# A change to a kernel

A Trainium2 kernel in Tile for eight cores. Each change is traced through the code before it is run; then its result is given, and at the end why.

## The inputs

From the reference program:

~~~python
kernel_name = 'mk_early_fusion_d1_tok_img1024_r4_2694e1'
~~~

The reference program's inputs, by name, type and shape, before any split over the cores:

~~~text
x: bfloat16 [8, 128, 128, 3]
txt: bfloat16 [8, 128, 256]
L0_tok_W: bfloat16 [768, 256]
L0_attn_Wq: bfloat16 [256, 256]
L0_attn_gq: bfloat16 [256]
L0_attn_bq: bfloat16 [256]
L0_attn_Wk: bfloat16 [256, 256]
L0_attn_gk: bfloat16 [256]
L0_attn_bk: bfloat16 [256]
L0_attn_Wv: bfloat16 [256, 256]
L0_attn_gv: bfloat16 [256]
L0_attn_bv: bfloat16 [256]
L0_attn_Wp: bfloat16 [256, 256]
L0_attn_bp: bfloat16 [256]
L0_ffn_W_fc: bfloat16 [1024, 256]
L0_ffn_ln_w: bfloat16 [1024]
L0_ffn_ln_b: bfloat16 [1024]
L0_ffn_W_proj: bfloat16 [256, 1024]
~~~

## The kernel

This version passes the check below.

~~~python
import contextlib
from concourse import mybir, masks
from concourse.replica_groups import (
    PhysicalAddress,
    get_dma_mask_from_physical,
    logical_to_physical_core_id,
)
BF = mybir.dt.bfloat16
F32 = mybir.dt.float32
ALU = mybir.AluOpType
ACT = mybir.ActivationFunctionType
AX = mybir.AxisListType
ET = mybir.EngineType
B = ("core_a", "core_b", "hbm")
NH = 1024
P = 96
def input_shard_spec():
    return {
        "x": (B, None, None, None),
        "txt": (B, None, None),
        "L0_ffn_W_fc": (B, None),
        "L0_ffn_W_proj": (None, B),
        "L0_ffn_ln_w": (B,),
        "L0_ffn_ln_b": (B,),
    }
def rank_address(arm, r):
    phys = logical_to_physical_core_id(arm.logical - arm.logical % 8 + r, arm.node_id_4)
    return PhysicalAddress.from_phys(phys, node_id=arm.node_id_4)
def kernel(tc, ins, outs):
    nc = tc.nc
    out = outs[0]
    V, S, G, T, SP = nc.vector, nc.scalar, nc.gpsimd, nc.tensor, nc.sync
    with contextlib.ExitStack() as es:
        sb = es.enter_context(tc.sbuf_pool(name="sb", bufs=1))
        tp = es.enter_context(tc.psum_pool(name="tp", bufs=2))
        mm = es.enter_context(tc.psum_pool(name="mm", bufs=2))
        big = es.enter_context(tc.psum_pool(name="big", bufs=3))
        st = es.enter_context(tc.psum_pool(name="st", bufs=1))
        es.enter_context(tc.manual_schedule(engines={ET.PE, ET.Activation, ET.DVE, ET.Pool, ET.SP}))
        x_sb = sb.tile([128, 512], BF, name="x_sb")
        wt = sb.tile([112, 8, 256], BF, name="wt")
        hA = sb.tile([P, 256], BF, name="hA")
        hB = sb.tile([P, 256], BF, name="hB")
        wn = sb.tile([128, 4, 2, 256], BF, name="wn")
        wfc = sb.tile([128, 256], BF, name="wfc")
        wpj = sb.tile([128, 2, 128], BF, name="wpj")
        vl = sb.tile([32, 128], BF, name="vl")
        vb = sb.tile([32, 128], BF, name="vb")
        bp = sb.tile([P, 256], BF, name="bp")
        junk = sb.tile([128, 256], BF, name="junk")
        eps = sb.tile([128, 1], F32, name="eps")
        V.memset(junk[:], 0.0)
        V.memset(eps[:], 1e-5)
        scr = sb.tile([128, 1], F32, name="scr")
        S.activation(scr[:], eps[:], ACT.Abs_reciprocal_sqrt)
        V.memset(x_sb[:, 0:64], 0.0)
        V.memset(x_sb[:, 448:512], 0.0)
        V.memset(wt[0:16], 0.0)
        V.memset(vl[:], 0.0)
        V.memset(vb[:], 0.0)
        SP.dma_start(out=x_sb[:, 64:448], in_=ins["x"][0].rearrange("p w c -> p (w c)"))
        SP.dma_start(out=wt[16:112], in_=ins["L0_tok_W"].rearrange("(g p) h -> p g h", g=8))
        SP.dma_start(out=hB[:], in_=ins["txt"][0, 32:128])
        SP.dma_start(out=hA[64:96], in_=ins["txt"][0, 0:32])
        SP.dma_start(out=wfc[:], in_=ins["L0_ffn_W_fc"][:, :])
        SP.dma_start(out=wpj[:], in_=ins["L0_ffn_W_proj"].rearrange("(k p) h -> p k h", p=128))
        for i, n in enumerate("qkv"):
            SP.dma_start(out=wn[:, i], in_=ins["L0_attn_W" + n].rearrange("(k p) d -> p k d", p=128))
        SP.dma_start(out=wn[:, 3], in_=ins["L0_attn_Wp"].rearrange("(k p) d -> p k d", p=128))
        SP.dma_start(out=bp[:], in_=ins["L0_attn_bp"].rearrange("(o d) -> o d", o=1).broadcast_to([P, 256]))
        for i, n in enumerate(("ffn_ln_w", "ffn_ln_b")):
            SP.dma_start(out=vl[i:i + 1], in_=ins["L0_" + n].rearrange("(k p) -> k p", p=128))
        for i, n in enumerate(("gq", "gk", "gv", "bq", "bk", "bv")):
            SP.dma_start(out=vb[2 * i:2 * i + 2], in_=ins["L0_attn_" + n].rearrange("(k p) -> k p", p=128))
        ident = sb.tile([128, 128], BF, name="ident")
        masks.make_identity(nc, ident[:])
        stt = st.tile([128, 512], F32, name="st")
        def warm(n):
            for _ in range(n):
                T.matmul(stt[:, 256:512], junk[:, 0:128], junk[:], start=True, stop=True)
        perm = sb.tile([128, 2, 8, 8], BF, name="perm")
        V.tensor_copy(perm[:], ident[:].rearrange("p (i g t) -> p t g i", g=8, t=2))
        xT = sb.tile([128, 9 * 64], BF, name="xT")
        V.memset(xT[:, 512:576], 0.0)
        ones_f = sb.tile([128, 128], F32, name="ones_f")
        V.memset(ones_f[:], 1.0)
        ones_b = sb.tile([128, 1], BF, name="ones_b")
        V.memset(ones_b[:], 1.0)
        flo = sb.tile([128, 1], F32, name="flo")
        V.memset(flo[:], 0.5e-6 / 8)
        mhalf = sb.tile([128, 6], F32, name="mhalf")
        V.memset(mhalf[:], -0.5)
        gs = sb.tile([128, 8, 2], F32, name="gs")
        bsv = sb.tile([128, 9, 2, 3], F32, name="bsv")
        bs = sb.tile([128, 9, 4, 3], F32, name="bs")
        bl = sb.tile([128, 4, 3], F32, name="bl")
        blv = sb.tile([128, 2, 3], F32, name="blv")
        G.memset(blv[:, :, 0], 1.0)
        G.memset(bl[:, :, 0], 1.0)
        G.memset(bl[:, 2, 0:1], 192.0)
        for t, j in ((bsv, 2), (bs, 4)):
            G.memset(t[:, 8], 0.0)
            G.memset(t[:, 8, :, 2], 8e-5)
        G.memset(bs[:, 8, 2, 2:3], 8 * 192e-5)
        wg = sb.tile([128, 8, 518], BF, name="wg")
        fg = [sb.tile([P, 7, 256], BF, name="fg%d" % c) for c in range(2)]
        cc_es = contextlib.ExitStack()
        cc = cc_es.enter_context(tc.collective(
            replica_groups=[list(range(8))],
            shared_outs=[gs[:], bsv[:, 0:8], bs[:, 0:8], wg[:], fg[0][:], fg[1][:]], sems=7))
        g = sb.tile([128, 8, 2, P + 1], BF, name="g")
        G.memset(g[:, :, :, P:P + 1], 1.0)
        qT = sb.tile([128, 518], BF, name="qT")
        G.memset(qT[:, 512:518], 1.0)
        bmask = sb.tile([128, 2, 128], BF, name="bmask")
        G.memset(bmask[:], 0.25)
        bm3 = bmask[:].rearrange("p a (j e) -> p a j e", e=16)
        G.affine_select(out=bm3, in_=bm3, pattern=[[0, 2], [-16, 8], [0, 16]], compare_op=ALU.is_ge, fill=0.0,
                        base=0, channel_multiplier=1)
        G.affine_select(out=bm3, in_=bm3, pattern=[[0, 2], [16, 8], [0, 16]], compare_op=ALU.is_ge, fill=0.0,
                        base=15, channel_multiplier=-1)
        xnT = sb.tile([128, 2, 2 * P], BF, name="xnT")
        s6 = sb.tile([P, 4, 6], F32, name="s6")
        mv = sb.tile([P, 4, 2], F32, name="mv")
        rs = sb.tile([P, 4], F32, name="rs")
        xn = sb.tile([P, 4, 256], BF, name="xn")
        def ln_rstd(i):
            S.activation(rs[:, i:i + 1], mv[:, i, 1:2], ACT.Abs_reciprocal_sqrt, bias=eps[:P])
        def ln_apply(src, i):
            V.tensor_scalar(xn[:, i], src, mv[:, i, 0:1], rs[:, i:i + 1], op0=ALU.subtract, op1=ALU.mult)
        def ln_T(p, i):
            for k in range(2):
                T.transpose(p[:, k], xn[:, i, k * 128:(k + 1) * 128], ident[:P, :P])
        warm(9)
        for t in range(2):
            p = tp.tile([128, 8, 64], F32, name="tp")
            pv = p[:].rearrange("c g (i j) -> c g i j", j=8)
            for j in range(8):
                c0 = 64 + 48 * j - (16, 64)[t]
                T.matmul(pv[:, :, :, j], x_sb[:, c0:c0 + 128], perm[:, t], start=True, stop=True)
            sl = slice(64 * t, 64 * t + 64)
            for h in range(2):
                (V.tensor_copy if t == 0 else S.copy)(
                    xT[sl, 256 * h:256 * h + 256], p[sl, 4 * h:4 * h + 4].rearrange("c g k -> c (g k)"))
        warm(3)
        hp = mm.tile([P, 256], F32, name="mm")
        for gi in range(8):
            T.matmul(hp[:], xT[0:112, gi * 64:gi * 64 + P], wt[:, gi], start=(gi == 0), stop=(gi == 7))
        V.bn_stats(s6[:, 1], hB[:])
        V.bn_aggr(mv[:, 1], s6[:, 1])
        ln_rstd(1)
        ln_apply(hB[:], 1)
        V.bn_stats(s6[64:96, 0], hA[64:96])
        pB = mm.tile([128, 2, P], BF, name="mm")
        ln_T(pB, 1)
        gl = sb.tile([128, 2], F32, name="gl")
        ab = sb.tile([128, 256], BF, name="ab")
        S.activation(ab[:], wfc[:], ACT.Abs, accum_out=gl[:, 0:1])
        S.activation(ab[:], wpj[:].rearrange("p k h -> p (k h)"), ACT.Abs, accum_out=gl[:, 1:2])
        cc.remote_dma_broadcast_einops(gs[:], gl[:], remote_sem=cc.sems[0], repeat="R p f -> S p R f")
        cc.wait_inc(cc.sems[0], 16, acquire=[gs[:]])
        wT = sb.tile([128, 4, 2, 256], BF, name="wT")
        def w_T(w, pool, name, copy):
            p = pool.tile([128, 2, 256], BF, name=name)
            for k in range(2):
                for eb in range(2):
                    T.transpose(p[:, k, eb * 128:(eb + 1) * 128],
                                wn[:, w, eb, k * 128:(k + 1) * 128], ident[:])
            return lambda: copy(wT[:, w], p[:])
        ev_q = w_T(0, tp, "tp", S.copy)
        ev_k = w_T(1, tp, "tp", S.copy)
        ev_v = w_T(2, big, "big", V.tensor_copy)
        qkv = [None] * 3
        for w in (2, 0, 1):
            qkv[w] = big.tile([128, 2, 2 * P], F32, name="big")
        bst = sb.tile([128, 5, 6], F32, name="bst")
        def qkv_mm(w, eb, c):
            for k in range(2):
                T.matmul(qkv[w][:, eb, c * P:(c + 1) * P], wT[:, w, k, eb * 128:(eb + 1) * 128],
                         xnT[:, k, c * P:(c + 1) * P], start=(k == 0), stop=(k == 1))
        V.bn_stats(s6[0:64, 0], hp[0:64])
        V.bn_aggr(mv[:, 0], s6[:, 0])
        S.copy(hA[0:64], hp[0:64])
        ln_rstd(0)
        ev_q()
        V.tensor_copy(xnT[:, :, P:2 * P], pB[:])
        ln_apply(hA[:], 0)
        ev_v()
        pA = mm.tile([128, 2, P], BF, name="mm")
        T.matmul(stt[:, 0:16], ones_f[:], gs[:].rearrange("p r f -> p (r f)"), start=True, stop=True)
        ln_T(pA, 0)
        ev_p = w_T(3, tp, "tp", S.copy)
        V.tensor_copy(xnT[:, :, 0:P], pA[:])
        th = sb.tile([128, 2, 8], F32, name="th")
        tpos = sb.tile([128, 2], F32, name="tpos")
        for i in range(2):
            S.activation(th[:, i], stt[:, 0:16].rearrange("p (r f) -> p f r", f=2)[:, i], ACT.Identity,
                         scale=0.5 / (256 * NH), bias=flo[:], accum_out=tpos[:, i:i + 1])
        ev_k()
        ev_p()
        for w, c in ((2, 1), (0, 1), (2, 0), (0, 0), (1, 1), (1, 0)):
            for eb in range(2):
                qkv_mm(w, eb, c)
        qn = sb.tile([128, 2, 256], BF, name="qn")
        qb = sb.tile([128, 2, 256], BF, name="qb")
        ws = (wfc[:], wpj[:].rearrange("p k h -> p (k h)"))
        qa = sb.tile([128, 256], BF, name="qa")
        def q_lo(i):
            V.tensor_scalar(qb[:, i], ws[i], -1.0, tpos[:, i:i + 1], op0=ALU.mult, op1=ALU.is_gt)
        q_lo(0)
        V.tensor_scalar(qa[:], ws[0], tpos[:, 0:1], None, op0=ALU.is_gt)
        q_lo(1)
        G.tensor_sub(qn[:, 0], qa[:], qb[:, 0])
        sq = sb.tile([128, 2, 2 * P], BF, name="sq")
        S.activation(sq[:, 0], qkv[1][:, 0], ACT.Identity, scale=1.0 / 192, accum_out=bl[:, 2, 1:2])
        S.activation(sq[:, 1], qkv[1][:, 0], ACT.Square, scale=-1.0, bias=bl[:, 2, 1:2],
                     accum_out=bl[:, 2, 2:3])
        for eb in range(2):
            V.bn_stats(bst[:, eb], qkv[2][:, eb])
        for eb in range(2):
            V.bn_aggr(blv[:, eb, 1:3], bst[:, eb])
        cc.remote_dma_broadcast_einops(bsv[:, 0:8].rearrange("p r e t -> p r (e t)"),
                                       blv[:].rearrange("p e t -> p (e t)"), remote_sem=cc.sems[6],
                                       repeat="R p f -> S p R f")
        cc.wait_inc(cc.sems[6], 16, acquire=[bsv[:, 0:8]])
        locs = ((0, 0, 0), (0, 1, 1), (1, 1, 3))
        for n, (w, eb, j) in enumerate(locs):
            V.bn_stats(bst[:, 2 + n], qkv[w][:, eb])
        for n, (w, eb, j) in enumerate(locs):
            V.bn_aggr(bl[:, j, 1:3], bst[:, 2 + n])
        cc.remote_dma_broadcast_einops(bs[:, 0:8].rearrange("p r e t -> p r (e t)"),
                                       bl[:].rearrange("p e t -> p (e t)"), remote_sem=cc.sems[1],
                                       repeat="R p f -> S p R f")
        cc.wait_inc(cc.sems[1], 16, acquire=[bs[:, 0:8]])
        qp = [tp.tile([128, 2, 128], BF, name="tp")]
        def q_T(i):
            for k in range(2):
                T.transpose(qp[i][:, k], qn[:, i, k * 128:(k + 1) * 128], ident[:])
        q_T(0)
        S.copy(qT[:, 0:256], qp[0][:].rearrange("p a b -> p (a b)"))
        py = []
        def residual(h):
            py.append(mm.tile([P, 256], F32, name="mm"))
            T.matmul(py[-1][:], ident[:P, :P], h[:], start=True, stop=False)
            T.matmul(py[-1][:], ident[:P, :P], bp[:], start=False, stop=False)
        residual(hA)
        vp = mm.tile([128, 2, 32], BF, name="mm")
        for i, t in enumerate((vl, vb)):
            T.transpose(vp[:, i], t[:], ident[:32, :32])
        lnv = sb.tile([128, 1], F32, name="lnv")
        lnvb = sb.tile([128, 2], BF, name="lnvb")
        gm = sb.tile([128, 2, 6], F32, name="gm")
        b4 = sb.tile([128, 6], F32, name="b4")
        S.activation(b4[:], vp[:, 1, 6:12], ACT.Copy, scale=4.0, bias=-4.0)
        S.mul(gm[:, 0], vp[:, 1, 0:6], 4.0)
        S.mul(gm[:, 1], vp[:, 1, 0:6], -4.0)
        S.mul(lnv[:], vp[:, 0, 0:1], NH ** 0.5)
        S.mul(lnvb[:, 0:1], vp[:, 0, 0:1], NH ** 0.5)
        S.copy(lnvb[:, 1:2], vp[:, 0, 1:2])
        S.activation(scr[:], eps[:], ACT.Sigmoid)
        qp.append(tp.tile([128, 2, 128], BF, name="tp"))
        ag = sb.tile([128, 6, 2], F32, name="ag")
        nm = sb.tile([128, 6], F32, name="nm")
        br = sb.tile([128, 6], F32, name="br")
        sc = sb.tile([128, 6], F32, name="sc")
        bi = sb.tile([128, 6], F32, name="bi")
        def aggr(*js):
            for j in js:
                V.bn_aggr(ag[:, j], bsv[:, :, j - 4] if j >= 4 else bs[:, :, j])
            js = slice(js[0], js[-1] + 1, 2)
            G.tensor_tensor(br[:, js], ag[:, js, 1], mhalf[:, js], op=ALU.pow)
        def means(j0, j1, st):
            V.tensor_mul(nm[:, j0:j1:st], ag[:, j0:j1:st, 0], gm[:, 1, j0:j1:st])
        def coef(j):
            js = slice(j, j + 1)
            V.scalar_tensor_tensor(bi[:, js], nm[:, js], br[:, js], b4[:, js], op0=ALU.mult, op1=ALU.add)
            V.tensor_mul(sc[:, js], gm[:, 0, js], br[:, js])
        qpT = sb.tile([128, 256], BF, name="qpT")
        pub = stt[:, 80:84]
        qps = qp[1][:].rearrange("p a b -> p (a b)")
        aggr(4)
        aggr(5)
        V.scalar_tensor_tensor(qn[:, 1], ws[1], tpos[:, 1:2], qb[:, 1], op0=ALU.is_gt, op1=ALU.subtract)
        means(4, 6, 1)
        warm(8)
        q_T(1)
        residual(hB)
        aggr(0)
        coef(4)
        aggr(2)
        V.tensor_copy(qpT[:], qps)
        coef(5)
        means(0, 4, 2)
        aggr(1, 3)
        for k in range(2):
            T.matmul(pub[:, 2 * k:2 * k + 2], qpT[:, k * 128:(k + 1) * 128], lnvb[:], start=True, stop=True)
        coef(0)
        V.tensor_scalar(qT[:, 256:512], qps, lnv[:], None, op0=ALU.mult)
        V.tensor_copy(qT[:, 513:517], pub[:])
        cc.remote_dma_broadcast_einops(wg[:], qT[:], remote_sem=cc.sems[2], repeat="R p f -> S p R f")
        cc.wait_inc(cc.sems[2], 16, acquire=[wg[:]])
        means(1, 4, 2)
        vT = sb.tile([128, 2, 2 * P], BF, name="vT")
        qs = sb.tile([128, 2, 2 * P], BF, name="qs")
        ks = sb.tile([128, 2, 2 * P], BF, name="ks")
        vs = sb.tile([P, 2, 2, 128], BF, name="vs")
        vv = sb.tile([128, 2, 128], BF, name="vv")
        M = sb.tile([128, 2, 256], BF, name="M")
        qk = sb.tile([128, 2, 2 * P], BF, name="qk")
        def sig(d, w, eb):
            j = 2 * w + eb
            S.activation(d[:, eb], qkv[w][:, eb], ACT.Sigmoid, bias=bi[:, j:j + 1], scale=sc[:, j:j + 1])
        pt = [tp.tile([P, 2, 128], BF, name="tp") for _ in range(2)]
        pm = []
        for eb in range(2):
            sig(vT, 2, eb)
            for c in range(2):
                T.transpose(pt[eb][:, c], vT[:, eb, c * P:(c + 1) * P], ident[:])
            V.tensor_copy(vs[:, eb], pt[eb][:])
            coef(2 - eb)
        for eb in range(2):
            sig(qs, 0, eb)
            if eb == 0:
                sig(ks, 1, eb)
        pvv = (stt[:, 0:128], big.tile([128, 128], F32, name="big")[:])
        for eb in range(2):
            for c in range(2):
                T.matmul(pvv[eb], vs[:, eb, c], vs[:, eb, c], start=(c == 0), stop=(c == 1))
            V.tensor_mul(vv[:, eb], pvv[eb], bmask[:, eb])
            if eb == 0:
                coef(3)
                sig(ks, 1, 1)
        V.tensor_mul(qk[:, 0], qs[:, 0], ks[:, 0])
        for eb in range(2):
            pm.append(tp.tile([128, 256], F32, name="tp"))
            T.matmul(pm[eb][:], vv[:, eb], wT[:, 3, eb], start=True, stop=True)
        V.tensor_copy(M[:, 0], pm[0][:])
        V.tensor_mul(qk[:, 1], qs[:, 1], ks[:, 1])
        S.copy(M[:, 1], pm[1][:])
        for c in range(2):
            for eb in range(2):
                T.matmul(py[c][:], qk[:, eb, c * P:(c + 1) * P], M[:, eb], start=False, stop=(eb == 1))
        x2T = sb.tile([128, 2, 2 * P], BF, name="x2T")
        ubf = sb.tile([128, 4], F32, name="ubf")
        ubc = sb.tile([128, 4], BF, name="ubc")
        V.bn_stats(s6[:, 2], py[0][:])
        V.bn_aggr(mv[:, 2], s6[:, 2])
        ln_rstd(2)
        V.bn_stats(s6[:, 3], py[1][:])
        V.bn_aggr(mv[:, 3], s6[:, 3])
        ln_rstd(3)
        S.activation(scr[:], eps[:], ACT.Gelu)
        warm(7)
        ln_apply(py[0][:], 2)
        V.tensor_reduce(ubf[:], wg[:, :, 513:517].rearrange("p r f -> p f r"), axis=AX.X, op=ALU.add)
        G.tensor_copy(ubc[:], ubf[:])
        seen = sb.tile([128, 4], F32, name="seen")
        for i, t in enumerate((gs[:, 0, 0:1], bsv[:, 0, 0, 0:1], bs[:, 0, 0, 0:1], wg[:, 0, 0:1])):
            G.tensor_copy(seen[:, i:i + 1], t)
        p2 = [tp.tile([128, 2, P], BF, name="tp") for _ in range(2)]
        ln_T(p2[0], 2)
        def half(k):
            ks_ = slice(128 * k, 128 * k + 128)
            V.tensor_scalar(xn[:, 3, ks_], py[1][:, ks_], mv[:, 3, 0:1], rs[:, 3:4], op0=ALU.subtract, op1=ALU.mult)
        half(0)
        V.tensor_copy(x2T[:, :, 0:P], p2[0][:])
        half(1)
        junk2 = sb.tile([P, P], BF, name="junk2")
        s2 = sb.tile([P, 2], F32, name="s2")
        pg = []
        pu = stt[:].rearrange("p (f a b) -> p f a b", f=2, b=128)
        def rows():
            for f in range(2):
                for k in range(2):
                    T.matmul(pu[:, f, k], ubc[:, 2 * k + f:2 * k + f + 1].broadcast_to([128, 128]), ident[:],
                             start=True, stop=True)
        def ffn1(c, j4):
            cs = slice(c * P, (c + 1) * P)
            if True:
                pf = big.tile([128, 4, P], F32, name="big")
                for i in range(4):
                    for k in range(2):
                        T.matmul(pf[:, i], wg[:, 4 * j4 + i, k * 128:(k + 1) * 128], x2T[:, k, cs],
                                 start=(k == 0), stop=(k == 1))
                js = slice(4 * j4, 4 * j4 + 4)
                S.activation(g[:, js, c, 0:P], pf[:], ACT.Gelu)
        ss = []
        def ffn_stats(c):
            ss.append(big.tile([P, P + 1], F32, name="big"))
            for j in range(8):
                T.matmul(ss[c][:], g[:, j, c, 0:P], g[:, j, c], start=(j == 0), stop=(j == 7))
        def ffn2(c, js, h=None):
            hs = slice(None) if h is None else slice(128 * h, 128 * h + 128)
            if js[0] == 0:
                pg.append(mm.tile([P, 256], F32, name="mm") if h else tp.tile([P, 256], F32, name="tp"))
            for j in js:
                T.matmul(pg[-1][:, hs], g[:, j, c, 0:P], wg[:, j, 256:512][:, hs], start=(j == 0),
                         stop=(c == 1 and j == 7))
        mu = sb.tile([P, 2, 256], BF, name="mu")
        mg = sb.tile([P, 2], F32, name="mg")
        vg = sb.tile([P, 2], F32, name="vg")
        rg = sb.tile([P, 2], F32, name="rg")
        f2 = [sb.tile([P, 256], BF, name="f2%d" % c) for c in range(2)]
        def ffn_var(c):
            c1 = slice(c, c + 1)
            s1 = ss[c][:, P:P + 1]
            V.tensor_scalar(mg[:, c1], s1, -1.0 / NH, None, op0=ALU.mult)
            V.scalar_tensor_tensor(junk2[:], ss[c][:, 0:P], NH * 1e-5, ident[:P, :P], op0=ALU.add, op1=ALU.mult,
                                   accum_out=s2[:, c1])
            V.tensor_scalar(vg[:, c1], s1, mg[:, c1], None, op0=ALU.mult)
            V.tensor_scalar(vg[:, c1], s2[:, c1], vg[:, c1], NH * 1e-5, op0=ALU.add, op1=ALU.max)
            G.tensor_tensor(rg[:, c1], vg[:, c1], mhalf[:P, c1], op=ALU.pow)
        def ffn_mean(c):
            S.activation(mu[:, c], ub[:P, 0:256], ACT.Copy, scale=mg[:, c:c + 1])
        def ffn_center(c, hs=slice(None)):
            T.matmul(pg[-1][:, hs], ident[:P, :P], mu[:, c, hs], start=False, stop=(c == 0))
        def ffn_out(c, p, hs=slice(None)):
            V.scalar_tensor_tensor(f2[c][:, hs], p[:, hs], rg[:, c:c + 1], hb[:, c, hs], op0=ALU.mult, op1=ALU.add)
        def send():
            o = [out[:, c * P:(c + 1) * P, :].rearrange("r p f -> p r f") for c in range(2)]
            for arm in tc.SwitchCoreId([ET.Pool, ET.SP], n=128):
                me = arm.logical % 8
                to = rank_address(arm, 0)
                if me:
                    mask = get_dma_mask_from_physical(arm.pa.phys, to.phys)
                    for c in range(2):
                        cc.remote_dma(fg[c][:, me - 1], f2[c][:], remote_sem=cc.sems[3 + c], pid=to.pnc,
                                      routing_id=to.rid, dma_engine_mask=mask,
                                      local_sem=None if c else cc.sems[5])
                    cc.wait_inc(cc.sems[5], bin(mask).count("1"), acquire_for_writing=[f2[0][:]],
                                block_collective=True)
                else:
                    n = sum(bin(get_dma_mask_from_physical(rank_address(arm, r).phys, to.phys)).count("1")
                            for r in range(1, 8))
                    for c in range(2):
                        SP.dma_start(out=o[c][:, 0], in_=f2[c][:])
                    for c in range(2):
                        cc.wait_inc(cc.sems[3 + c], n, acquire=[fg[c][:]])
                        SP.dma_start(out=o[c][:, 1:8], in_=fg[c][:])
        ub = sb.tile([128, 512], BF, name="ub")
        hb = sb.tile([P, 2, 256], F32, name="hb")
        rows()
        ffn1(0, 0)
        ln_T(p2[1], 3)
        V.tensor_copy(x2T[:, :, P:2 * P], p2[1][:])
        V.tensor_copy(ub[:], stt[:])
        for c in range(2):
            V.tensor_add(hb[:, c], py[c][:], ub[:P, 256:512])
        ffn1(0, 1)
        ffn1(1, 0)
        ffn1(1, 1)
        ffn_stats(0)
        ffn2(0, range(3))
        ffn_stats(1)
        ffn2(0, range(3, 8))
        ffn_var(0)
        ffn_mean(0)
        ffn_var(1)
        ffn_mean(1)
        ffn_center(0)
        ffn_out(0, pg[0])
        for h in range(2):
            hs = slice(128 * h, 128 * h + 128)
            ffn2(1, range(7), h)
            ffn_center(1, hs)
            ffn2(1, range(7, 8), h)
            ffn_out(1, pg[-1], hs)
        send()
        cc_es.close()
~~~

## The check

Each version is built for the chip and then run in the instruction-level simulator with its race detector on. The run must end, and the outputs must be finite and agree with the reference within bounds. A version can fail by a data race, a semaphore race, a deadlock, NaN or inf, wrong values, a read of memory that it has not written, or a refusal by the build. The simulator fills memory that was never written with NaN and refuses most reads of bytes that still belong to an earlier tile. Tile gives a tile its slot at its first write; tiles of one tag take their slots in the order in which the code first writes them, while other ready work may be reordered; a deadlock over slots is found when the kernel is built.

## Change 1, to the kernel above

~~~diff
--- before.py
+++ after.py
@@ -296,10 +296,6 @@
             T.matmul(pub[:, 2 * k:2 * k + 2], qpT[:, k * 128:(k + 1) * 128], lnvb[:], start=True, stop=True)
         coef(0)
         V.tensor_scalar(qT[:, 256:512], qps, lnv[:], None, op0=ALU.mult)
-        V.tensor_copy(qT[:, 513:517], pub[:])
-        cc.remote_dma_broadcast_einops(wg[:], qT[:], remote_sem=cc.sems[2], repeat="R p f -> S p R f")
-        cc.wait_inc(cc.sems[2], 16, acquire=[wg[:]])
-        means(1, 4, 2)
         vT = sb.tile([128, 2, 2 * P], BF, name="vT")
         qs = sb.tile([128, 2, 2 * P], BF, name="qs")
         ks = sb.tile([128, 2, 2 * P], BF, name="ks")
@@ -310,14 +306,23 @@
         def sig(d, w, eb):
             j = 2 * w + eb
             S.activation(d[:, eb], qkv[w][:, eb], ACT.Sigmoid, bias=bi[:, j:j + 1], scale=sc[:, j:j + 1])
-        pt = [tp.tile([P, 2, 128], BF, name="tp") for _ in range(2)]
+        pt = [tp.tile([P, 2, 128], BF, name="tp")]
         pm = []
         for eb in range(2):
             sig(vT, 2, eb)
+            if eb:
+                pt.append(big.tile([P, 2, 128], BF, name="big"))
             for c in range(2):
                 T.transpose(pt[eb][:, c], vT[:, eb, c * P:(c + 1) * P], ident[:])
             V.tensor_copy(vs[:, eb], pt[eb][:])
-            coef(2 - eb)
+            if eb == 0:
+                V.tensor_copy(qT[:, 513:517], pub[:])
+                cc.remote_dma_broadcast_einops(wg[:], qT[:], remote_sem=cc.sems[2], repeat="R p f -> S p R f")
+                cc.wait_inc(cc.sems[2], 16, acquire=[wg[:]])
+                coef(2)
+                means(1, 4, 2)
+            else:
+                coef(1)
         for eb in range(2):
             sig(qs, 0, eb)
             if eb == 0:
@@ -327,10 +332,9 @@
             for c in range(2):
                 T.matmul(pvv[eb], vs[:, eb, c], vs[:, eb, c], start=(c == 0), stop=(c == 1))
             V.tensor_mul(vv[:, eb], pvv[eb], bmask[:, eb])
-            if eb == 0:
-                coef(3)
-                sig(ks, 1, 1)
-        V.tensor_mul(qk[:, 0], qs[:, 0], ks[:, 0])
+        coef(3)
+        sig(ks, 1, 1)
+        G.tensor_mul(qk[:, 0], qs[:, 0], ks[:, 0])
         for eb in range(2):
             pm.append(tp.tile([128, 256], F32, name="tp"))
             T.matmul(pm[eb][:], vv[:, eb], wT[:, 3, eb], start=True, stop=True)
@@ -399,16 +403,17 @@
         mu = sb.tile([P, 2, 256], BF, name="mu")
         mg = sb.tile([P, 2], F32, name="mg")
         vg = sb.tile([P, 2], F32, name="vg")
+        sq1 = sb.tile([P, 2], F32, name="sq1")
         rg = sb.tile([P, 2], F32, name="rg")
         f2 = [sb.tile([P, 256], BF, name="f2%d" % c) for c in range(2)]
         def ffn_var(c):
             c1 = slice(c, c + 1)
             s1 = ss[c][:, P:P + 1]
-            V.tensor_scalar(mg[:, c1], s1, -1.0 / NH, None, op0=ALU.mult)
+            S.activation(sq1[:, c1], s1, ACT.Square, scale=NH ** -0.5)
             V.scalar_tensor_tensor(junk2[:], ss[c][:, 0:P], NH * 1e-5, ident[:P, :P], op0=ALU.add, op1=ALU.mult,
                                    accum_out=s2[:, c1])
-            V.tensor_scalar(vg[:, c1], s1, mg[:, c1], None, op0=ALU.mult)
-            V.tensor_scalar(vg[:, c1], s2[:, c1], vg[:, c1], NH * 1e-5, op0=ALU.add, op1=ALU.max)
+            V.tensor_scalar(mg[:, c1], s1, -1.0 / NH, None, op0=ALU.mult)
+            V.tensor_scalar(vg[:, c1], s2[:, c1], sq1[:, c1], NH * 1e-5, op0=ALU.subtract, op1=ALU.max)
             G.tensor_tensor(rg[:, c1], vg[:, c1], mhalf[:P, c1], op=ALU.pow)
         def ffn_mean(c):
             S.activation(mu[:, c], ub[:P, 0:256], ACT.Copy, scale=mg[:, c:c + 1])
~~~

### Trace

1. The diff, hunk by hunk.
 - Hunk 1 removes the copy `qT[:, 513:517] <- pub`, the `wg` broadcast with its wait on `cc.sems[2]`, and `means(1, 4, 2)`.
 - Hunk 2 makes `pt` one `tp` tile plus one `big` tile allocated at `eb == 1`. It puts the removed four lines in the `eb == 0` trip after `vs[:, 0]`, around `coef(2)`; `coef(1)` stays in the second trip.
 - Hunk 3 moves `coef(3)` and `sig(ks, 1, 1)` behind both `vv` products, and moves the `qk[:, 0]` product from Vector to GpSimd.
 - Hunk 4 adds `sq1` [96, 2] F32, computes s1²/NH by `ACT.Square` on Scalar, moves `mg` after the accumulating op, and makes the variance a subtraction.

2. Does `pub` survive until its later copy? `pub = stt[:, 80:84]`. It is written by the two `T.matmul(pub[:, 2 * k:2 * k + 2], ...)`. The next write to `stt` is `pvv[0] = stt[:, 0:128]`, which covers columns 80 to 83. In program order the copy stands in the `eb == 0` trip of the `vT` loop, while `T.matmul(pvv[eb], ...)` stands two loops later. The `warm(8)` writes to columns 256:512 come before `pub`. Tile therefore records copy-before-matmul as a write-after-read on `stt`, and the copy reads the intended values.

3. Is `qT` complete when the broadcast reads it? Columns 0:256 come from `S.copy(qT[:, 0:256], ...)`, 256:512 from the Vector `tensor_scalar` still in place, 512:518 from the `G.memset` to 1.0, and 513:517 from the moved copy directly before the broadcast. All 518 columns are written. Nothing writes `qT` afterwards.

4. Semaphore `cc.sems[2]`: one broadcast and one `wait_inc(..., 16, acquire=[wg[:]])`, both moved together. The order over the collectives is still sems 0, 6, 1, 2, the same on every core, then 3 to 5. The first readers of `wg` are `V.tensor_reduce(ubf...)`, the `seen` copy and `ffn1`, all later. Can a core wait before sending? The send needs `qT` and, in program order, only `vs[:, 0]`; neither needs a peer's `wg`. The count is met by every core's send.

5. Coefficients, tested for reads before writes. `means(0, 4, 2)` gives `nm` columns 0 and 2; `means(1, 4, 2)` gives 1 and 3, from `ag` filled by `aggr(1, 3)`.
 - `coef(2)` now precedes `means(1, 4, 2)` but needs only `nm[2]`, from the earlier call.
 - `coef(1)` is in trip `eb == 1`, after `means(1, 4, 2)`.
 - `coef(3)` is later still.
 - `sig(qs,0,0)` uses j=0, done before the loop; `sig(ks,1,0)` uses j=2; `sig(qs,0,1)` uses j=1; `sig(ks,1,1)` uses j=3, directly after `coef(3)`.
 Every bias and scale column exists under its name before its read.

6. Slots of `tp` (2). From `qp[0]`, the order of first writes is qp[0], qp[1], pt[0], pm[0], pm[1], p2[0], p2[1], pg[0].
 - pt[0] takes the slot of qp[0], whose last reader is the `S.copy` into `qT`.
 - pm[0] takes that of qp[1], last read by `V.tensor_scalar(qT[:, 256:512], qps, ...)`, before the loop.
 - pm[1] takes that of pt[0], last read by the `vs[:, 0]` copy.
 - p2[0] and p2[1] follow `M[:, 0]` and `M[:, 1]`.
 Each release stands ahead of the dependent write.

7. Slots of `big` (3). The `ev_v` transpose takes A, qkv[2] B, qkv[0] C, and qkv[1] A again after `ev_v()`.
 - pt[1] needs a free slot: B frees after `sig(vT, 2, 1)`, the last read of qkv[2], which is on the line before the allocation and which the transposes need anyway.
 - pvv[1] needs C, freed after `sig(qs, 0, 1)`, or B, freed after the `vs[:, 1]` copy.
 - The first `pf` needs A, freed after `sig(ks, 1, 1)`, or another slot already free.
 Could the wait for C close a cycle? The Scalar queue is sig(vT,0), sig(vT,1), sig(qs,0), sig(ks,0), sig(qs,1). Those need coef(2) and coef(1), and both precede `vv[:, 0]` on Vector. Vector waits for pt[0], pt[1], pvv[0], pvv[1] in TensorE's own order. No edge points backwards.

8. Moving `sig(ks, 1, 1)` behind `vv[:, 1]`: Vector runs vv[0], vv[1], coef(3); Scalar then runs sig(ks,1,1); Vector's `qk[:, 1]` follows `M[:, 0]`. pm[0] needs only vv[0] and `wT[:, 3]`. The first `pf` wants qkv[1]'s slot only after these, and sig(ks,1,1) needs no later TensorE work. No cycle.

9. PSUM content. pt[1] is a 2-byte tile of 512 bytes in a 2 KiB bank, written by two transposes of even unit-step runs. The Trainium skill's PSUM page says such elements land at their own addresses. The tag already held a BF tile from `w_T(2, big, ...)`. pvv[1] begins with `start=(c == 0)`, so stale bits there are cleared. pvv[0]'s group has `stt` to itself.

10. `G.tensor_mul(qk[:, 0], qs[:, 0], ks[:, 0])`: three SBUF bf16 operands, so the GpSimd ban on PSUM is not touched. If Pool sits behind the sems[2] wait, the product is only delayed: no core's send depends on it. The `py` matmuls get their order after it from Tile's read-after-write.

11. `ffn_var` arithmetic. With scale 1/32, Square gives s1²/1024 = s1²/NH. `s2` is the diagonal plus NH·1e-5. `tensor_scalar` with `op0=ALU.subtract` computes input minus scalar, the sense `ln_apply` uses with the mean, so vg = s2 − s1²/NH, then the max. The old form was s2 + s1·(−s1/NH): the same value. `mg` is still written before `ffn_mean(c)` and no longer feeds `vg`.

12. `sq1` operands: a Scalar read of PSUM [96, 1] F32 and a write to SBUF F32, both legal. Column c is written before the Vector read of column c. The new name differs from `sq`. The tile's growth is a few bytes.

13. Does the Scalar read of `ss[c]` collide with Vector's reads of the same bank? The PSUM page counts reads against reads as a collision. Tile serialises any same-bank pair on two engines within one tensor, and both accesses are to the one tile `ss[c]`. As to a cycle: Square(0) waits for TensorE only; `ffn_mean(0)` waits for Vector's mg[0]; Vector's vg[0] waits for Square(0), which is earlier on Scalar. Square(1) follows ffn_mean(0), and Vector's part for c=1 comes after its part for c=0. It closes.

14. Weighing. No fault was found. The riskiest access is the delayed read of `pub` in the bank that `pvv[0]` overwrites, closed by the copy standing ahead of `T.matmul(pvv[eb], ...)` in the same tracked tile. Next is pt[1] in `big`, closed by `sig(vT, 2, 1)` releasing qkv[2]. The forecast is that the version passes.

Verdict before the run: it passes the check (chance of passing: 90 in 100).

### Result

The version passed the check.

## Why change 1 passed

A near version deadlocked:

~~~text
concourse.bass_interp.DeadlockException: Deadlock detected!
Tile mm_394 (needed by I-395, InstMatmult from kernel.py::244) is waiting for a slot of tag 'mm' (without tag= or offset=, a tile's tag is its name) of pool 'mm' (bufs=2); all of that tag's slots are held by mm_354, mm_357.
If the tiles on a line above must be live at the same time, raise bufs= for their tag or give some of them another tag.
Core 0, ins I-396, InstMatmult from kernel.py::245 deadlocked waiting for instruction I-395, InstMatmult from kernel.py::244 to start in instruction I-396
[cut]
~~~

From that version to this one:

~~~diff
--- before.py
+++ after.py
@@ -245,6 +245,5 @@
             T.matmul(py[-1][:], ident[:P, :P], bp[:], start=False, stop=False)
         residual(hA)
-        vpt = mm.tile([128, 320], BF, name="mm")
-        vp = vpt[:, 256:320].rearrange("p (i f) -> p i f", i=2)
+        vp = mm.tile([128, 2, 32], BF, name="mm")
         for i, t in enumerate((vl, vb)):
             T.transpose(vp[:, i], t[:], ident[:32, :32])
@@ -308,11 +307,13 @@
             j = 2 * w + eb
             S.activation(d[:, eb], qkv[w][:, eb], ACT.Sigmoid, bias=bi[:, j:j + 1], scale=sc[:, j:j + 1])
-        pt = (tp.tile([P, 2, 128], BF, name="tp")[:], vpt[0:P, 0:256].rearrange("p (c e) -> p c e", c=2))
+        pt = [tp.tile([P, 2, 128], BF, name="tp")]
         pm = []
         for eb in range(2):
             sig(vT, 2, eb)
+            if eb:
+                pt.append(big.tile([P, 2, 128], BF, name="big"))
             for c in range(2):
                 T.transpose(pt[eb][:, c], vT[:, eb, c * P:(c + 1) * P], ident[:])
-            V.tensor_copy(vs[:, eb], pt[eb])
+            V.tensor_copy(vs[:, eb], pt[eb][:])
             if eb == 0:
                 V.tensor_copy(qT[:, 513:517], pub[:])
~~~

The easiest break is the home of the second transpose buffer. Change 1 moves it from `tp` to `pt.append(big.tile([P, 2, 128], BF, name="big"))`. The `big` tag has three slots, held by the three `qkv` tiles when the loop starts. `sig(vT, 2, eb)` at `eb == 1`, printed just before the append, is the last read of `qkv[2]`. The transposes need its result anyway, so waiting for that slot adds no backward edge.

The near version kept the buffer inside `vpt`, a tile of `mm` with two slots. Its last reader was then `V.tensor_copy(vs[:, eb], pt[eb])` in the second trip. `residual(hB)` needs an `mm` slot earlier in TensorE's printed order, under `manual_schedule`. By then `py[0]` and `vpt` hold both slots, and `py[0]` is read until the `hb` additions, far behind `residual(hB)`. The message says `mm_394` waits on `mm_354` and `mm_357`; by the order in which the code makes the `mm` tiles these are `py[1]`, `py[0]` and `vpt`. I-395 is the first matmul of `residual`.

In the passing version `vp` is last read by `S.copy(lnvb[:, 1:2], vp[:, 0, 1:2])`, before `residual(hB)`, so its slot frees in time. The rule, that a slot must be released by work that does not stand behind the waiter, comes from the message and the code. The build-time deadlock reached no chip.

The trace in hindsight. Step 7 decided it: it shows `big` full with three `qkv` tiles and `qkv[2]` released by `sig(vT, 2, 1)`. Step 2 closes the other risk, since the `pub` copy precedes `pvv[0]`. Step 6's list stops at pg[0]; `ffn2(1, ..., 0)` also takes a `tp` slot, because `if h` is false for 0. Step 10's case "If Pool sits behind the sems[2] wait" does not arise: that `wait_inc` holds no engine. The trace did not examine `mm`, whose tiles this change leaves alone. The pass settles the build's verdict on slots and the simulator's verdict on ordering and values, including step 11's subtraction sense; it settles nothing about the chip, so step 13's shared bank rests on Tile's ordering.

To carry over. When a PSUM buffer moves to another tag or is packed into an existing tile, find the last access, read or write, of each tile holding that tag's slots, and check that at least one of these does not stand behind the next first write that needs a slot.
